# A change to a kernel

A Trainium2 kernel in Tile for eight cores. Each change is traced through the code before it is run; then its result is given, and at the end why.

## The inputs

From the reference program:

~~~python
kernel_name = 'mk_prb_d1_jaxref_r8_58dbd1'
~~~

The reference program's inputs, by name, type and shape, before any split over the cores:

~~~text
L0_attn_x: bfloat16 [16, 512, 128]
L0_attn_ln_g: bfloat16 [128]
L0_attn_ln_b: bfloat16 [128]
L0_attn_Wq: bfloat16 [128, 128]
L0_attn_bq: bfloat16 [128]
L0_attn_Wk: bfloat16 [128, 128]
L0_attn_bk: bfloat16 [128]
L0_attn_Wv: bfloat16 [128, 128]
L0_attn_bv: bfloat16 [128]
L0_ffn_router_w: bfloat16 [8, 128]
L0_ffn_expert_bias: bfloat16 [8]
L0_ffn_w1: bfloat16 [8, 256, 128]
L0_ffn_w3: bfloat16 [8, 256, 128]
L0_ffn_w2: bfloat16 [8, 128, 256]
L0_ffn_sw1: bfloat16 [2, 256, 128]
L0_ffn_sw3: bfloat16 [2, 256, 128]
L0_ffn_sw2: bfloat16 [2, 128, 256]
~~~

## The kernel

This version passes the check below. Parts that the changes do not touch are left out, as marked.

~~~python
import ml_dtypes
import numpy as np
from concourse import mybir
import concourse.bass as bass
F32 = mybir.dt.float32
BF = mybir.dt.bfloat16
I32 = mybir.dt.int32
U32 = mybir.dt.uint32
AF = mybir.ActivationFunctionType
ALU = mybir.AluOpType
AX = mybir.AxisListType
EPS = 1e-5
SHIFT = 60.0
SAFE_BOUND = 132.0
NT = 23
def input_shard_spec():
    return {"L0_attn_x": (("core_a", "core_b", "hbm"), None, None)}
def _consts():
    p = np.arange(128)
    ident = np.eye(128)
    blockones = (p[:, None] // 8 == np.arange(16)[None, :]).astype(np.float64)
    sel = np.zeros((128, 64))
    for j in range(4):
# ... lines 24 to 31 stand in the diff
    place = np.zeros((128, 4, 128))
    spare = np.zeros((128, 4))
    for i in h:
        place[i, i % 4, spare_row[i]] = 1.0
        spare[spare_row[i], i % 4] = 1.0
    bfc = np.concatenate([bfc, place.reshape(128, 512).astype(ml_dtypes.bfloat16)], axis=1)
    iota = np.tile(np.arange(8, dtype=np.float32)[None, :], (128, 1))
    e = np.arange(8)
# ... lines 40 to 46 stand in the diff
    nc = tc.nc
    out = outs[0]
    x = ins["L0_attn_x"]
# ... lines 50 to 79 stand in the diff
            nc.sync.dma_start(out=dst, in_=src, transpose=True)
        tload(w1s[:].rearrange("p t h -> p (t h)"), ins["L0_ffn_sw1"].rearrange("e h d -> (e h) d"))
        for i, n in enumerate(("L0_attn_Wq", "L0_attn_Wk", "L0_attn_Wv")):
# ... lines 83 to 96 stand in the diff
        vecs = sb.tile([128, 3], BF, name="vecs")
        for i, n in enumerate(("L0_attn_ln_g", "L0_attn_ln_b", "L0_attn_bq")):
            nc.gpsimd.dma_start(out=vecs[:, i : i + 1], in_=ins[n][:].rearrange("(p o) -> p o", o=1))
        bv = sb.tile([128, 128], BF, name="bv")
        nc.gpsimd.dma_start(
            out=bv[:], in_=ins["L0_attn_bv"][:].rearrange("(o p) -> o p", o=1).to_broadcast([128, 128])
        )
        rw_n = sb.tile([8, 128], BF, name="rw_n")
        nc.gpsimd.dma_start(out=rw_n[:], in_=ins["L0_ffn_router_w"][:, :])
        eb = sb.tile([128, 8], BF, name="eb")
        nc.gpsimd.dma_start(
            out=eb[:], in_=ins["L0_ffn_expert_bias"][:].rearrange("(o p) -> o p", o=1).to_broadcast([128, 8])
# ... lines 109 to 115 left out
        def clear_v(b, eng):
            eng.memset(vp[:, b].rearrange("p k h c -> p (k h c)").bitcast(F32), 0.0)
            eng.memset(vp[:, b, :, :, 8:9], 1.0)
# ... lines 119 to 121 left out
        bc = lambda ap, sh: ap.to_broadcast(sh)
        mv = sb.tile([128, 2, 4, 2], F32, name="mv")
        rs = sb.tile([128, 2, 2, 4], F32, name="rs")
        xn = sb.tile([128, 2, 4, 128], BF, name="xn")
# ... lines 126 to 136 left out
        def var_eps(b, kind):
            if kind:
                nc.vector.tensor_scalar(ve[:, b, 1], mv[:, b, :, 1], 1.0 + EPS, EPS * EPS, ALU.mult, ALU.add)
            else:
                nc.vector.tensor_scalar(ve[:, b, 0], mv[:, b, :, 1], EPS, None, ALU.add)
# ... lines 142 to 144 left out
        def norm_rows(b, kind, js=range(4)):
            dst = (xn, xb)[kind]
            for j in js:
                rstd = rs[:, b, kind, j : j + 1]
                if b == 0:
                    nc.vector.tensor_scalar(
                        dst[:, b, j], x_sb[:, b, j], mv[:, b, j, 0:1], rstd, ALU.subtract, ALU.mult
                    )
                else:
                    nc.gpsimd.tensor_scalar(
                        dst[:, b, j], x_sb[:, b, j], rstd, nmr[:, kind, j : j + 1], ALU.mult, ALU.add
                    )
        tps = {}
        def norm_t(b, kind, tag):
            tp = tps[b, kind] = bank(tag, BF, "tp")
            for j in range(4):
                nc.tensor.transpose(tp[:, j * 128 : j * 128 + 128], (xn, xb)[kind][:, b, j], ident)
        def norm_evac(b, kind):
            if kind == 0:
                if b == 0:
                    nc.scalar.activation(xnT[:, b], tps[b, 0][:], AF.Copy)
                else:
                    nc.vector.tensor_copy(xnT[:, b], tps[b, 0][:])
            else:
# ... lines 169 to 194 stand in the diff
            nc.vector.tensor_tensor(ggs[:, b, u], h3[:], ggs[:, b, u], ALU.mult)
        base = sb.tile([128, 2, 4, 128], F32, name="base")
        def shared_w2(b, tag, qts=range(4)):
            fp = bank(tag, name="fp")
            for qt in qts:
                for u in range(4):
                    nc.tensor.matmul(
                        fp[:, qt * 128 : qt * 128 + 128],
                        lhsT=ggs[:, b, u, qt * 128 : qt * 128 + 128],
                        rhs=w2s[:, u % 2, u // 2],
                        start=(u == 0),
                        stop=(u == 3),
# ... lines 207 to 236 stand in the diff
                    engines=[mybir.EngineType.SP],
                    min_val=0,
                    max_val=14,
# ... lines 240 to 250 stand in the diff
            w = 128 * len(tiles(g))
            for h in range(2):
                for i, k in enumerate(tiles(g)):
# ... lines 254 to 273 stand in the diff
            for i, k in enumerate(tiles(g)):
# ... lines 275 to 289 stand in the diff
                nc.gpsimd.indirect_dma_start(
                    out=yg[:, t, c],
                    out_offset=None,
                    in_=y_d[:, :],
                    in_offset=bass.IndirectOffsetOnAxis(ap=s_u[:, c, t : t + 1], axis=0),
                )
        def combine(t):
            for c in range(2):
                bt = base[:, t // 4, t % 4]
                nc.vector.scalar_tensor_tensor(bt, yg[:, t, c], wch[:, c, t : t + 1], bt, ALU.mult, ALU.add)
# ... lines 300 to 308 left out
        def q_part(b, tag):
            pq = bank(tag, name="pq")
            nc.tensor.matmul(pq[:], lhsT=wqkv[:, 0], rhs=xaT[:, b], start=True, stop=True)
            ps["q", b] = pq
        def q_evac(b):
            if b == 0:
                nc.scalar.activation(qT[:, b], ps["q", b][:], AF.Identity, bias=bqs[:], scale=8.0**-0.5)
            else:
                nc.vector.tensor_scalar(qT[:, b], ps["q", b][:], vecs[:, 2:3], 8.0**-0.5, ALU.add, ALU.mult)
        def q_copies(b):
            nc.sync.dma_start(out=qx[:, :, b], in_=qT[:, b].unsqueeze(1).to_broadcast([128, 3, 512]))
        def k_part(b, tag):
            pk = bank(tag, name="pk")
            nc.tensor.matmul(pk[:], lhsT=wqkv[:, 1], rhs=xaT[:, b], start=True, stop=True)
            ps["k", b] = pk
        def k_evac(b):
            nc.vector.tensor_scalar(
                kT[:, b], ps["k", b][:], 1.0, 0.0, ALU.mult, ALU.add, accum_out=nkb[:, b : b + 1]
            )
            nc.vector.tensor_scalar(nkb[:, b : b + 1], nkb[:, b : b + 1], -1.0 / 512, None, ALU.mult)
        def k_centre(b):
            eng = nc.vector
            eng.tensor_scalar(kc[:, b], kT[:, b], 1.0, nkb[:, b : b + 1], ALU.mult, ALU.add)
        def k_mask(b, gs):
            for g in gs:
                if b or g == 0:
                    nc.vector.tensor_scalar(
                        kg[:, g, b], kT[:, b], nkb[:, b : b + 1], kmask[:, g : g + 1], ALU.add, ALU.mult
                    )
                else:
                    nc.gpsimd.tensor_scalar(kg[:, g, b], kc[:, b], kmask[:, g : g + 1], 0.0, ALU.mult, ALU.add)
        def v_part(b, tag):
            pv = psB.tile([128, 4, 128], F32, name="pv", tag=tag)
            for kt in range(4):
                nc.tensor.matmul(
                    pv[:, kt], lhsT=xaT[:, b, kt * 128 : kt * 128 + 128], rhs=wqkv[:, 2], start=True, stop=True
                )
            ps["v", b] = pv
        def v_evac(b):
            nc.vector.tensor_tensor(
                vp[:, b, :, :, 0:8],
                ps["v", b][:].rearrange("p k (h d) -> p k h d", d=8),
                bc(bv[:].rearrange("p (h d) -> p h d", d=8).unsqueeze(1), [128, 4, 16, 8]),
                ALU.add,
            )
        rt = {}
        def router_a(tag):
            rp = bank(tag, BF, "rp")
            nc.tensor.transpose(rp[:, 0:8], rw_n[:], ident[0:8, 0:8])
            rt["rwT"] = sb.tile([128, 8], BF, name="rwT")
            nc.vector.tensor_copy(rt["rwT"][:], rp[:, 0:8])
        def router_mm(tag):
            rwT = rt["rwT"]
            lp = rt["lp"] = psB.tile([128, 9, 8], F32, name="lp", tag=tag)
# ... lines 363 to 366 left out
        def router_steps():
            lp = rt["lp"]
# ... lines 369 to 371 left out
            yield
# ... lines 373 to 375 left out
            nc.vector.tensor_tensor(t1[:], bc(mu, S), bc(ls[:, 8:9], S), ALU.mult)
            yield
            nc.vector.tensor_tensor(lg[:], ls[:, 0:8], t1[:], ALU.subtract)
            yield
            nc.vector.tensor_tensor(
                lg[:].rearrange("p (b j) e -> p b j e", b=2),
                lg[:].rearrange("p (b j) e -> p b j e", b=2),
                bc(rs[:, :, 0].unsqueeze(3), [128, 2, 4, 8]),
                ALU.mult,
            )
            yield
            nc.vector.tensor_tensor(lg[:], lg[:], bc(eb[:].unsqueeze(1), S), ALU.add)
            yield
            mx = sb.tile(S, F32, name="mx")
            ix = sb.tile(S, U32, name="ix")
            for t in range(8):
                nc.vector.max(mx[:, t], lg[:, t])
            yield
            df = rt["df"] = sb.tile([128, 8], F32, name="df")
# ... lines 395 to 397 left out
            yield
            oh = sb.tile([128, 2, 8, 8], F32, name="oh")
            iota = iota8.unsqueeze(1)
            nc.vector.tensor_tensor(oh[:, 0], bc(iota, S), bc(ix[:, :, 0:1], S), ALU.is_equal)
            nc.vector.tensor_tensor(oh[:, 1], bc(iota, S), bc(ix[:, :, 1:2], S), ALU.is_equal)
            m = sb.tile([128, 64], BF, name="m")
            flat = lambda ap: ap.rearrange("p t e -> p (t e)")
            nc.vector.tensor_tensor(m[:], flat(oh[:, 0]), flat(oh[:, 1]), ALU.add)
            yield
            rk = bank(rt["tag"], name="rk")
# ... lines 408 to 413 left out
            nc.tensor.matmul(rk[:, 0:64], lhsT=before, rhs=m[:], start=True, stop=False, skip_group_check=True)
# ... lines 415 to 420 left out
            nc.vector.tensor_scalar(nq[:], rk[:, 64:72], 1.0 / 128, None, ALU.mult)
            yield
            c88 = sb.tile(S, F32, name="c88")
            nc.vector.tensor_tensor(c88[:], bc(iota8.unsqueeze(1), S), bc(nq[:].unsqueeze(2), S), ALU.is_lt)
            te = sb.tile([128, 8], F32, name="te")
            nc.vector.tensor_reduce(te[:], c88[:], op=ALU.add, axis=AX.X)
            yield
            b88 = before8.rearrange("p (e f) -> p e f", e=8)
            nc.vector.tensor_tensor(c88[:], b88, bc(te[:].unsqueeze(1), S), ALU.mult)
            tb = sb.tile([128, 8], F32, name="tb")
            nc.vector.tensor_reduce(tb[:], c88[:], op=ALU.add, axis=AX.X)
            yield
            sl = sb.tile(S, F32, name="sl")
            rk3 = rk[:, 0:64].rearrange("p (t e) -> p t e", e=8)
            nc.vector.scalar_tensor_tensor(sl[:], bc(tb[:].unsqueeze(1), S), 128.0, rk3, ALU.mult, ALU.add)
            nc.vector.tensor_tensor(
                oh[:].rearrange("p c t e -> p c (t e)"),
                oh[:].rearrange("p c t e -> p c (t e)"),
                bc(flat(sl[:]).unsqueeze(1), [128, 2, 64]),
                ALU.mult,
            )
# ... lines 442 to 481 stand in the diff
            E8 = [1, 24, 8]
            nc.vector.tensor_tensor(ce[:], bc(ee[:].unsqueeze(1), E8), bc(iota24[0:1].unsqueeze(2), E8), ALU.is_le)
# ... lines 484 to 503 stand in the diff
            eng.tensor_tensor(sq[:, 0], qT[:, b], qT[:, b], ALU.mult)
            nc.vector.tensor_tensor(sq[:, 1], kc[:, b], kc[:, b], ALU.mult)
        def bound_mm(tag):
            np_ = bank(tag, name="np")[:, 0:128].rearrange("p (t i h) -> p t i h", t=4, i=2)
            for t in range(4):
                for i in range(2):
                    nc.tensor.matmul(
                        np_[:, t, i], lhsT=sq[:, i, t * 128 : t * 128 + 128], rhs=blk, start=True, stop=True
                    )
            bd["np"] = np_
        def bound_a():
            bd["nm"] = wk.tile([128, 32], F32, name="nm")
            nc.vector.tensor_reduce(bd["nm"][:], bd["np"].rearrange("p t i h -> p (i h) t"), op=ALU.max, axis=AX.X)
        def bound_b(tag):
            tp = bank(tag, name="nmT")[0:32, 0:128]
            nc.tensor.transpose(tp, bd["nm"][:], identf)
            bd["cm"] = wk.tile([32, 1], F32, name="cm32")
            nc.vector.tensor_reduce(bd["cm"][:], tp, op=ALU.max, axis=AX.X)
        def bound_c(tag, b):
            rp = bank(tag, name="rowp")[0:1, 0:32]
            nc.tensor.matmul(rp, lhsT=bd["cm"][:], rhs=identf[0:32, 0:32], start=True, stop=True)
            row = wk.tile([1, 32], F32, name="row")
            nc.vector.tensor_copy(row[:], rp)
            nc.vector.tensor_tensor(row[:, 0:16], row[:, 0:16], row[:, 16:32], ALU.mult)
            bm = wk.tile([1, 1], F32, name="bm")
            nc.vector.tensor_reduce(bm[:], row[:, 0:16], op=ALU.max, axis=AX.X)
# ... lines 530 to 533 left out
        def true_max(b):
            for h in range(16):
                j, g = h // 4, h % 4
                r = slice(32 * j, 32 * j + 32)
                for qt in range(4):
                    s2 = bank("m0", name="s2")
# ... lines 540 to 542 left out
                    nc.vector.tensor_reduce(cmx[:, qt, h : h + 1], s2[:], op=ALU.max, axis=AX.X)
            nc.vector.tensor_scalar(cmb[:], cmx[:], -1.0, SHIFT, ALU.mult, ALU.add)
            cp = bank("m0", BF, "cmp")[0:16, :].rearrange("h (q t) -> h q t", q=4)
            for qt in range(4):
                nc.tensor.transpose(cp[:, qt], cmb[:, qt], ident)
            nc.vector.tensor_copy(cmt[:], cp)
            for g in range(4):
                nc.vector.tensor_scalar(kg[:, g, b], kg[:, g, b], spare[:, g : g + 1], None, ALU.add)
                pl = bank("m0", name="pl")
                nc.tensor.matmul(
                    pl[:], lhsT=place[0:16, g], rhs=cmt[:].rearrange("h q t -> h (q t)"), start=True, stop=True
                )
                qd = qT[:, b] if g == 0 else qx[:, g - 1, b]
                nc.vector.scalar_tensor_tensor(qd, qd, kept[:, g : g + 1], pl[:], ALU.mult, ALU.add)
# ... lines 557 to 562 left out
        def scores_half(G, kp, split):
            qp, g = halves(G, kp)
            ss = [psS.tile([128, 2, 4, 2, 64], F32, name="s", tag="S") for _ in range(2)]
            for jps in ((1,), (0,)) if split else ((0, 1),):
# ... lines 567 to 579 left out
                for jp in jps:
                    p = ptiles[G, kp, jp] = pp.tile([128, 2, 4, 128], BF, name="p")
                    nc.scalar.activation(p[:], ss[jp][:].rearrange("k j t q p -> k j t (q p)"), AF.Exp, bias=-SHIFT)
        def redo_scores(G, kp):
            b, qh, g = groups[G]
            for j in range(4):
                r = slice(32 * j, 32 * j + 32)
                s1 = bank("m0", name="s1")
# ... lines 588 to 598 left out
        def scores(G, kp, split=False):
            b, qh, g = groups[G]
            if G >= 12:
                scores_half(G, kp, split)
                return
            ss = [psS.tile([128, 2, 2, 256], F32, name="s", tag="S") for _ in range(2)]
            for jps in ((1,), (0,)) if split else ((0, 1),):
                for k2 in range(2):
                    kt = 2 * kp + k2
                    for jp in jps:
                        for j in (2 * jp, 2 * jp + 1):
                            r = slice(32 * j, 32 * j + 32)
                            nc.tensor.matmul(
                                ss[j // 2][:, j % 2, k2],
                                lhsT=kg[r, g, b, kt * 128 : kt * 128 + 128],
                                rhs=QG(g, b, slice(qh * 256, qh * 256 + 256), r),
                                start=True,
                                stop=True,
                            )
                for jp in jps:
                    ptiles[G, kp, jp] = pp.tile([128, 2, 2, 256], BF, name="p")
                    nc.scalar.activation(ptiles[G, kp, jp][:], ss[jp][:], AF.Exp, bias=-SHIFT)
        def weighted(G, kp, jps=(0, 1)):
            b, qh, g = groups[G]
            if kp == 0 and 0 in jps:
                avt[G] = psB.tile([128, 512], F32, name="av", tag="m0")
            av = avt[G]
# ... lines 626 to 654 left out
        def av_evac(G, cols=slice(0, 256)):
            avss[G] = wk.tile([128, 256], BF, name="avs")
            nc.vector.tensor_copy(avss[G][:, cols], avt[G][:, cols])
        def finish_half(G, tag, kps=(0, 1)):
# ... lines 659 to 661 left out
            ypb = psB.tile([128, 512], F32, name="yp", tag=tag)
            yp = ypb[r, 0 : 128 * n].rearrange("p (k q c) -> p k q c", k=n, q=2)
            for i, kp in enumerate(kps):
                for q in range(2):
                    c = 128 * kp + 64 * q
                    nc.tensor.matmul(yp[:, i, q], lhsT=avss[G][:, c : c + 64], rhs=sel, start=True, stop=True)
            normalize(ypb, r, g, n)
        def normalize(ypb, r, g, n, between=None):
            yp = ypb[r, 0 : 128 * n].rearrange("p (k j c) -> p k j c", k=n, c=16)
            rc = wk.tile([128, 2, 8], F32, name="rch")
            nc.vector.reciprocal(rc[r, 0:n], yp[:, :, :, 8])
            if between:
                between()
            nc.vector.tensor_tensor(
                yall[r, 1, 2:4].rearrange("p q j g d -> p g (q j) d")[:, g : g + n],
                yp[:, :, :, 0:8],
                bc(rc[r, 0:n].unsqueeze(3), [r.stop - r.start, n, 8, 8]),
                ALU.mult,
# ... lines 680 to 692 left out
        def finish(G, tag="m1"):
            if G >= 12:
                finish_half(G, tag)
                return
            b, qh, g = groups[G]
            avs = avss.pop(G)
            ypb = psB.tile([128, 512], F32, name="yp", tag=tag)
            yp = ypb[:, 0:128].rearrange("p (q j c) -> p q j c", q=2, j=4)
            for q in range(2):
                nc.tensor.matmul(
                    yp[:, q].rearrange("p j c -> p (j c)"),
                    lhsT=avs[:, q * 128 : q * 128 + 128],
                    rhs=sel,
                    start=True,
                    stop=True,
                )
            rc = wk.tile([128, 2, 4], F32, name="rc")
            nc.vector.reciprocal(rc[:], yp[:, :, :, 8])
            qs = slice(2 * qh, 2 * qh + 2)
            nc.vector.tensor_tensor(
                yall[:, b, qs, :, g], yp[:, :, :, 0:8], bc(rc[:].unsqueeze(3), [128, 2, 4, 8]), ALU.mult
            )
        def last_add(qp, g0, g1):
            r = slice(64 * qp, 64 * qp + 64)
            merge = lambda ap: ap[r, 1, 2:4].rearrange("p q j g d -> p (q j) (g d)")[:, :, 8 * g0 : 8 * g1]
            nc.vector.tensor_tensor(
                merge(outt),
                merge(yall),
                base[r, 1, 2:4].rearrange("p q (j e) -> p (q j) e", j=4)[:, :, 8 * g0 : 8 * g1],
                ALU.add,
            )
        every = sb.tile([128, 4, 8, 256], BF, name="every")
        def send(c, r=slice(0, 128)):
            b, qh = c // 2, c % 2
            qs = slice(2 * qh, 2 * qh + 2)
            src = outt[r, b, qs].rearrange("p q j g d -> p (q j g d)")
            if c < 3:
                nc.vector.tensor_tensor(
                    src,
                    yall[:, b, qs].rearrange("p q j g d -> p (q j g d)"),
                    base[:, b, qs].rearrange("p q d -> p (q d)"),
                    ALU.add,
                )
            got = every[r, c]
            name = "s%d_%d" % (c, r.start)
            with tc.collective(replica_groups=[list(range(8))], shared_outs=[got], sems=1, stream=name) as cc:
                (recv,) = cc.sems
                inc = cc.remote_dma_broadcast_einops(got, src, remote_sem=recv, repeat="R p f -> S p R f")
                cc.wait_inc(recv, inc, acquire=[got])
            ov = out.rearrange("(r b) (p h f) d -> b h p r (f d)", b=2, p=128, h=2)[b, qh, r]
            half = ov.shape[0] // 2
            for h in (slice(0, half), slice(half, 2 * half)):
                nc.sync.dma_start(out=ov[h], in_=got[h])
        def send_last():
            rs_ = [slice(64, 88), slice(88, 128)]
            src = [outt[r, 1, 2:4].rearrange("p q j g d -> p (q j g d)") for r in rs_]
            got = [every[r, 3] for r in rs_]
# ... lines 750 to 760 left out
        A, B = "m0", "m1"
        with tc.manual_schedule(engines={E.PE, E.Activation, E.DVE, E.Pool, E.SP}):
            def keep_warm(n, pool, tag):
                wm = pool.tile([128, 512], F32, name="wm", tag=tag)
                for i in range(n):
                    nc.tensor.matmul(
                        wm[:].rearrange("p (a c) -> p a c", a=4),
                        lhsT=onesb[:],
                        rhs=onesb[:].unsqueeze(1).to_broadcast([128, 4, 128]),
                        start=True,
                        stop=True,
# ... lines 772 to 777 stand in the diff
                aggr(0, j - 1)
            aggr(0, 3)
            var_eps(0, 0)
            var_eps(0, 1)
            merged = lambda t, b: t[:, b].rearrange("p k j -> p (k j)")
            nc.scalar.activation(merged(rs, 0), merged(ve, 0), AF.Sqrt)
            nc.scalar.activation(warm[:, 1:2], warm[:, 0:1], AF.Silu)
# ... lines 785 to 787 left out
            norm_t(0, 1, A)
            norm_rows(0, 0)
            norm_t(0, 0, B)
            norm_evac(0, 1)
            norm_evac(0, 0)
            nc.vector.tensor_scalar(bqs[:], vecs[:, 2:3], 8.0**-0.5, None, ALU.mult)
            k_part(0, A)
            q_part(0, "S")
            q_evac(0)
            k_evac(0)
# ... lines 798 to 804 stand in the diff
            shared_h1(0, 1)
            squares(0)
            k_mask(0, (1,))
            stat(1, 1)
            stat(1, 2)
            aggr(1, 0)
            stat(1, 3)
# ... lines 812 to 817 left out
            scores(0, 0)
            router_a(B)
            bound_mm(A)
            bound_a()
            router_mm(B)
            bound_b(A)
            rt["tag"] = B
            R = router_steps()
            step = lambda: next(R)
            step()
            bound_c(A, 0)
            step()
            scores(0, 1)
            nc.vector.scalar_tensor_tensor(
                nmr[:], rs[:, 1], -1.0, bc(mv[:, 1, :, 0].unsqueeze(1), [128, 2, 4]), ALU.mult, ALU.mult
            )
# ... lines 834 to 840 stand in the diff
            v_part(0, A)
            step()
            step()
            scores(1, 0)
            step()
            v_evac(0)
            step()
            step()
            scores(1, 1)
            router_th()
            def redo_if_unsafe(b, spec):
                v = nc.values_load(flag[0:1, b : b + 1], min_val=0, max_val=1)
                with tc.If(v == 0):
                    true_max(b)
                    for G in spec:
                        for kp in range(2):
                            redo_scores(G, kp)
            redo_if_unsafe(0, (0, 1))
            def av(G):
# ... lines 860 to 971 stand in the diff
            yp2 = psB.tile([128, 512], F32, name="yp2", tag=B)
            weighted_direct(yp2, 0, 0)
            weighted_direct(yp2, 0, 1)
            finish_half(14, A)
            yp3 = psS.tile([128, 512], F32, name="yp3", tag="S")
            weighted_direct(yp3, 1, 0)
# ... lines 978 to 982 left out
~~~

## The check

Each version is built for the chip and then run in the instruction-level simulator with its race detector on. The run must end, and the outputs must be finite and agree with the reference within bounds. A version can fail by a data race, a semaphore race, a deadlock, NaN or inf, wrong values, a read of memory that it has not written, or a refusal by the build. The simulator fills memory that was never written with NaN and refuses most reads of bytes that still belong to an earlier tile. Tile gives a tile its slot at its first write; tiles of one tag take their slots in the order in which the code first writes them, while other ready work may be reordered; a deadlock over slots is found when the kernel is built. The race detector takes semaphore waits and drains, with what follows from them, as order. Queue order serves between TensorE's matmuls and transposes, except in the row-tile case below; on another engine it does not order a compute instruction's write after an earlier compute instruction's read, whatever the distance. It also counts as data races, when nothing orders them, two engines on one PSUM bank and 32-partition quadrant, reads included; two matmuls from different row tiles of one tiling mode into one bank and quadrant; and two Pool instructions in which different Q7 cores both read or both write the same 16 partitions, the cores being counted from each operand's start partition. A wait on an engine's compute instruction covers its earlier compute instructions. Most reads of SBUF or PSUM bytes last written under another tensor's name are refused, padding included.

## Change 1, to the kernel above

~~~diff
--- before.py
+++ after.py
@@ -24,8 +24,7 @@
         for c in range(9):
             sel[32 * j + c, 16 * j + c] = 1.0
     before = (p[:, None] < p[None, :]).astype(np.float64)
-    row = np.tile(p[None, :].astype(np.float64), (128, 1))
-    bfc = np.concatenate([ident, blockones, sel, before, row], axis=1).astype(ml_dtypes.bfloat16)
+    bfc = np.concatenate([ident, blockones, sel, before], axis=1).astype(ml_dtypes.bfloat16)
     mk = (p[:, None] % 32 // 8 == np.arange(4)[None, :]).astype(np.float32)
     h = np.arange(16)
     spare_row = 32 * (h // 4) + 8 * ((h % 4 + 1) % 4)
@@ -40,7 +39,7 @@
     before8 = np.tile((e[None, :] < e[:, None]).astype(np.float32).reshape(1, 64), (128, 1))
     iota24 = np.tile(np.arange(24, dtype=np.float32)[None, :], (128, 1))
     fc = np.concatenate(
-        [mk, iota, np.eye(128), spare, 1.0 - spare, before8, p[:, None], iota24], axis=1
+        [mk, iota, np.eye(128), spare, 1.0 - spare, before8, iota24], axis=1
     ).astype(np.float32)
     return bfc, fc
 def kernel(tc, ins, outs):
@@ -50,30 +49,31 @@
     bfc_np, fc_np = _consts()
     bfc_d = nc.inline_tensor(bfc_np, name="bf_consts")
     fc_d = nc.inline_tensor(fc_np, name="f_consts")
-    xn_d = nc.dram_tensor("xn_dram", [1024, 128], BF)
+    xs_d = nc.dram_tensor("xs_dram", [128 * NT, 128], BF)
     y_d = nc.dram_tensor("y_dram", [128 * NT, 128], F32)
     with tc.sbuf_pool(name="sb", bufs=1) as sb, tc.sbuf_pool(name="work", bufs=2) as wk, tc.sbuf_pool(
-        name="pp", bufs=15
-    ) as pp, tc.sbuf_pool(name="wp", bufs=4) as wpool, tc.sbuf_pool(name="gp", bufs=3) as gp, tc.psum_pool(name="psS", bufs=3) as psS, tc.psum_pool(name="psB", bufs=1) as psB:
+        name="pp", bufs=12
+    ) as pp, tc.psum_pool(name="psS", bufs=3) as psS, tc.psum_pool(name="psB", bufs=1) as psB:
         x_sb = sb.tile([128, 2, 4, 128], BF, name="x_sb")
         for b in range(2):
             nc.sync.dma_start(out=x_sb[:, b], in_=x[b].rearrange("(p j) d -> p j d", p=128))
-        bfc = sb.tile([128, 976], BF, name="bfc")
+        bfc = sb.tile([128, 848], BF, name="bfc")
         nc.scalar.dma_start(out=bfc[:, 0:208], in_=bfc_d[:, 0:208])
-        fc = sb.tile([128, 237], F32, name="fc")
+        fc = sb.tile([128, 236], F32, name="fc")
         ident, blk, sel = bfc[:, 0:128], bfc[:, 128:144], bfc[:, 144:208]
-        before, row128 = bfc[:, 208:336], bfc[:, 336:464]
-        before8, pcol, iota24 = fc[:, 148:212], fc[:, 212:213], fc[:, 213:237]
-        place = bfc[:, 464:976].rearrange("p (g m) -> p g m", g=4)
+        before = bfc[:, 208:336]
+        before8, iota24 = fc[:, 148:212], fc[:, 212:236]
+        place = bfc[:, 336:848].rearrange("p (g m) -> p g m", g=4)
         spare, kept = fc[:, 140:144], fc[:, 144:148]
         kmask, iota8, identf = fc[:, 0:4], fc[:, 4:12], fc[:, 12:140]
         w1s = sb.tile([128, 4, 128], BF, name="w1s")
         w3s = sb.tile([128, 4, 128], BF, name="w3s")
         w2s = sb.tile([128, 2, 2, 128], BF, name="w2s")
         wcat = sb.tile([128, 3, 16, 128], BF, name="wcat")
-        xg = sb.tile([128, 24, 128], BF, name="xg")
-        w2r = xg[:, 0:16].rearrange("p (a e) d -> p a e d", a=2)
-        wts = {}
+        gg = sb.tile([128, 6, 2, 512], BF, name="gg")
+        w2r = gg[:, 0:2].rearrange("p g a t -> p (g a t)").rearrange("p (a e d) -> p a e d", a=2, d=128)
+        wt = sb.tile([128, 6, 4, 3, 2, 128], BF, name="wt")
+        wts = [wt[:, g] for g in range(6)]
         xrT = sb.tile([128, 2, 512], BF, name="xrT")
         wqkv = sb.tile([128, 3, 128], BF, name="wqkv")
         def tload(dst, src):
@@ -83,14 +83,14 @@
             nc.sync.dma_start(out=wqkv[:, i], in_=ins[n][:, :])
         tload(xrT[:].rearrange("p b t -> p (b t)"), x.rearrange("b t d -> (b t) d"))
         nc.sync.dma_start(out=fc[:], in_=fc_d[:, :])
-        nc.sync.dma_start(out=bfc[:, 208:464], in_=bfc_d[:, 208:464])
+        nc.sync.dma_start(out=bfc[:, 208:336], in_=bfc_d[:, 208:336])
         def late_loads():
             tload(wcat[:, 0].rearrange("p t h -> p (t h)"), ins["L0_ffn_w1"].rearrange("e h d -> (e h) d"))
             tload(wcat[:, 1].rearrange("p t h -> p (t h)"), ins["L0_ffn_w3"].rearrange("e h d -> (e h) d"))
             tload(w2r.rearrange("p a e d -> p a (e d)"), ins["L0_ffn_w2"].rearrange("e d h -> (e d) h"))
             for a in range(2):
                 nc.sync.dma_start(out=wcat[:, 2].rearrange("p (e a) d -> p a e d", a=2)[:, a], in_=w2r[:, a])
-            nc.sync.dma_start(out=bfc[:, 464:976], in_=bfc_d[:, 464:976])
+            nc.sync.dma_start(out=bfc[:, 336:848], in_=bfc_d[:, 336:848])
         def small_loads():
             tload(w3s[:].rearrange("p t h -> p (t h)"), ins["L0_ffn_sw3"].rearrange("e h d -> (e h) d"))
             tload(w2s[:].rearrange("p a e d -> p a (e d)"), ins["L0_ffn_sw2"].rearrange("e d h -> (e d) h"))
@@ -169,26 +169,13 @@
                 nc.vector.tensor_scalar(xaT[:, b], tps[b, 1][:], vecs[:, 0:1], vecs[:, 1:2], ALU.mult, ALU.add)
         def bank(tag, dtype=F32, name="bk"):
             return (psS if tag == "S" else psB).tile([128, 512], dtype, name=name, tag=tag)
-        scr = sb.tile([128, 2048], BF, name="scr")
         ggs = sb.tile([128, 2, 4, 512], BF, name="ggs")
-        th = scr[:].bitcast(F32).rearrange("p (a t) -> p a t", a=2)
-        opened = []
-        def open_gate(dst, hp, w):
-            nc.scalar.activation(th[:, :, 0:w], hp[:, :, 0:w], AF.Tanh, scale=0.5)
-            opened.append((dst, hp, w))
-        def shut_gate():
-            for dst, hp, w in opened:
-                nc.vector.scalar_tensor_tensor(dst, th[:, :, 0:w], 1.0, hp[:, :, 0:w], ALU.add, ALU.mult)
-            opened.clear()
         def shared_h1(b, pair):
             hp = psS.tile([128, 2, 512], F32, name="hp", tag="S")
             u = 2 * pair
             for i in range(2):
                 nc.tensor.matmul(hp[:, i], lhsT=w1s[:, u + i], rhs=xnT[:, b], start=True, stop=True)
-            if b == 0:
-                nc.scalar.activation(ggs[:, b, u : u + 2], hp[:], AF.Silu)
-            else:
-                open_gate(ggs[:, b, u : u + 2], hp, 512)
+            nc.scalar.activation(ggs[:, b, u : u + 2], hp[:], AF.Silu)
         def shared_h3(b, u, tag):
             h3 = bank(tag, name="h3")
             nc.tensor.matmul(h3[:], lhsT=w3s[:, u], rhs=xnT[:, b], start=True, stop=True)
@@ -207,30 +194,34 @@
                     )
             bv_ = base[:, b].rearrange("p q d -> p (q d)")
             xv = x_sb[:, b].rearrange("p q d -> p (q d)")
-            if b == 0:
-                nc.vector.tensor_tensor(bv_, fp[:], xv, ALU.add)
-            else:
-                nc.vector.scalar_tensor_tensor(bv_, fp[:], 0.5, xv, ALU.mult, ALU.add)
-        idx = sb.tile([128, 24], U32, name="idx")
+            nc.vector.tensor_tensor(bv_, fp[:], xv, ALU.add)
         s_u = sb.tile([128, 2, 8], U32, name="s_u")
         wch = sb.tile([128, 2, 8], F32, name="wch")
         ek = sb.tile([1, 24], I32, name="ek")
-        xgT, ggr = {}, {}
-        gg1 = sb.tile([128, 2, 512], BF, name="gg1")
-        ysb = sb.tile([128, 512], F32, name="ysb")
+        xgT = sb.tile([128, 6, 4, 128], BF, name="xgT")
+        ysb = sb.tile([128, 2, 512], F32, name="ysb")
         yg = wcat[:, 0:2].rearrange("p m u d -> p (m u d)").bitcast(F32).rearrange("p (t c d) -> p t c d", t=8, c=2)
         def tiles(g):
             return range(4 * g, min(4 * g + 4, NT))
-        def dispatch(g):
-            for k in tiles(g):
-                nc.gpsimd.indirect_dma_start(
-                    out=xg[:, k],
-                    out_offset=None,
-                    in_=xn_d[:, :],
-                    in_offset=bass.IndirectOffsetOnAxis(ap=idx[:, k : k + 1], axis=0),
+        def blank():
+            zero = sb.tile([128, 128], BF, name="zero")
+            nc.gpsimd.memset(zero[:].bitcast(F32), 0.0)
+            nc.sync.dma_start(
+                out=xs_d[:, :].rearrange("(a p) d -> p a d", p=128), in_=zero[:].unsqueeze(1).to_broadcast([128, NT, 128])
+            )
+        sent = []
+        def dispatch(t):
+            for c in range(2):
+                i = nc.gpsimd.indirect_dma_start(
+                    out=xs_d[:, :],
+                    out_offset=bass.IndirectOffsetOnAxis(ap=s_u[:, c, t : t + 1], axis=0),
+                    in_=xn[:, t // 4, t % 4],
+                    in_offset=None,
                 )
+                for o in sent:
+                    tc.declare_no_dep(i.ins, o.ins, reason="every (token, choice) has a slot of its own")
+                sent.append(i)
         def fetch(g):
-            wts[g] = wpool.tile([128, 4, 3, 2, 128], BF, name="wt")
             for i, k in enumerate(tiles(g)):
                 v = nc.values_load(
                     ek[0:1, k : k + 1],
@@ -240,11 +231,12 @@
                     skip_runtime_bounds_check_because="clamped to 7 and doubled when computed",
                 )
                 nc.sync.dma_start(out=wts[g][:, i], in_=wcat[:, :, bass.ds(v, 2)])
-        def turn(g):
-            n = len(tiles(g))
-            xgT[g] = gp.tile([128, 4, 128], BF, name="xgT")
+        def turn(g0, g1):
+            a0, a1 = 4 * g0, min(4 * g1, NT)
             nc.sync.dma_start(
-                out=xgT[g][:, 0:n], in_=xg[:, 4 * g : 4 * g + n].rearrange("p a d -> p (a d)"), transpose=True
+                out=xgT[:, g0:g1].rearrange("p g a s -> p (g a s)")[:, 0 : 128 * (a1 - a0)],
+                in_=xs_d[128 * a0 : 128 * a1, :],
+                transpose=True,
             )
         def routed_h1(g):
             hp = psS.tile([128, 2, 512], F32, name="hp", tag="S")
@@ -254,20 +246,19 @@
                     nc.tensor.matmul(
                         hp[:, h, 128 * i : 128 * i + 128],
                         lhsT=wts[g][:, i, 0, h],
-                        rhs=xgT[g][:, i],
+                        rhs=xgT[:, g, i],
                         start=True,
                         stop=True,
                     )
-            ggr[g] = gg1
-            open_gate(ggr[g][:, :, 0:w], hp, w)
+            nc.scalar.activation(gg[:, g, :, 0:w], hp[:, :, 0:w], AF.Silu)
         def routed_h3(g, h, tag):
             h3 = bank(tag, name="h3")
             w = 128 * len(tiles(g))
             for i, k in enumerate(tiles(g)):
                 nc.tensor.matmul(
-                    h3[:, 128 * i : 128 * i + 128], lhsT=wts[g][:, i, 1, h], rhs=xgT[g][:, i], start=True, stop=True
+                    h3[:, 128 * i : 128 * i + 128], lhsT=wts[g][:, i, 1, h], rhs=xgT[:, g, i], start=True, stop=True
                 )
-            nc.vector.tensor_tensor(ggr[g][:, h, 0:w], h3[:, 0:w], ggr[g][:, h, 0:w], ALU.mult)
+            nc.vector.tensor_tensor(gg[:, g, h, 0:w], h3[:, 0:w], gg[:, g, h, 0:w], ALU.mult)
         def routed_w2(g, tag):
             yp = bank(tag, name="y")
             n = len(tiles(g))
@@ -275,15 +266,16 @@
                 for h in range(2):
                     nc.tensor.matmul(
                         yp[:, 128 * i : 128 * i + 128],
-                        lhsT=ggr[g][:, h, 128 * i : 128 * i + 128],
+                        lhsT=gg[:, g, h, 128 * i : 128 * i + 128],
                         rhs=wts[g][:, i, 2, h],
                         start=(h == 0),
                         stop=(h == 1),
                     )
-            nc.vector.tensor_copy(ysb[:, 0 : 128 * n], yp[:, 0 : 128 * n])
+            ys = ysb[:, g % 2]
+            nc.vector.tensor_copy(ys[:, 0 : 128 * n], yp[:, 0 : 128 * n])
             nc.sync.dma_start(
                 out=y_d[512 * g : 512 * g + 128 * n, :].rearrange("(a p) d -> p a d", p=128),
-                in_=ysb[:, 0 : 128 * n].rearrange("p (a d) -> p a d", d=128),
+                in_=ys[:, 0 : 128 * n].rearrange("p (a d) -> p a d", d=128),
             )
         def collect(t):
             for c in range(2):
@@ -442,40 +434,8 @@
             sf = sb.tile([128, 16], F32, name="sf")
             nc.vector.tensor_reduce(sf[:], oh[:].rearrange("p c t e -> p (c t) e"), op=ALU.add, axis=AX.X)
             yield
-            su = s_u[:].rearrange("p c t -> p (c t)")
-            nc.vector.tensor_copy(su, sf[:])
-            au = sb.tile([128, 16], U32, name="au")
-            nc.vector.tensor_scalar(au[:], su, 7, None, ALU.logical_shift_right)
-            af = sb.tile([128, 16], F32, name="af")
-            nc.vector.tensor_copy(af[:], au[:])
-            bf = sb.tile([128, 16], F32, name="bf")
-            nc.vector.scalar_tensor_tensor(bf[:], af[:], -128.0, sf[:], ALU.mult, ALU.add)
-            yield
-            oa = sb.tile([128, 2, 8, 24], BF, name="oa")
-            A = [128, 16, 24]
-            oa3 = oa[:].rearrange("p c t a -> p (c t) a")
-            nc.vector.tensor_tensor(oa3, bc(iota24.unsqueeze(1), A), bc(af[:].unsqueeze(2), A), ALU.is_equal)
-            pa = sb.tile([128, 16, 2, 24], BF, name="pa")
-            nc.vector.tensor_scalar(pa[:, :, 0], oa3, pcol, None, ALU.mult)
-            for c in range(2):
-                nc.vector.tensor_tensor(
-                    pa[:, 8 * c : 8 * c + 8, 1], oa[:, c], bc(iota8.unsqueeze(2), [128, 8, 24]), ALU.mult
-                )
-            yield
-            ob = scr[:].rearrange("p (i b) -> p i b", b=128)
-            for i in range(16):
-                eng = nc.vector if i < 11 else nc.gpsimd
-                eng.tensor_scalar(ob[:, i], row128, bf[:, i : i + 1], None, ALU.is_equal)
-            yield
-            ik = bank(rt["tag"], name="ik")
-            for i in range(16):
-                nc.tensor.matmul(
-                    ik[:, 0:48],
-                    lhsT=ob[:, i],
-                    rhs=pa[:, i].rearrange("p h a -> p (h a)"),
-                    start=(i == 0),
-                    stop=(i == 15),
-                )
+            nc.vector.tensor_copy(s_u[:].rearrange("p c t -> p (c t)"), sf[:])
+            yield
             ee = sb.tile([1, 8], F32, name="ee")
             nc.vector.tensor_tensor(ee[:], tb[0:1], te[0:1], ALU.add)
             ce = sb.tile([1, 24, 8], F32, name="ce")
@@ -484,20 +444,17 @@
             ef = sb.tile([1, 24], F32, name="ef")
             nc.vector.tensor_reduce(ef[:], ce[:], op=ALU.add, axis=AX.X)
             nc.vector.tensor_scalar(ek[:], ef[:], 7.0, 2.0, ALU.min, ALU.mult)
-            ih = sb.tile([128, 24], F32, name="ih")
-            nc.vector.tensor_scalar(ih[:], ik[:, 24:48], 128.0, None, ALU.mult)
-            nc.vector.tensor_tensor(idx[:], ih[:], ik[:, 0:24], ALU.add)
             yield
         def router_th():
             th = rt["th"] = sb.tile([128, 8], F32, name="th")
             nc.scalar.activation(th[:], rt["df"][:], AF.Tanh, scale=0.5)
         def router_weights():
             th = rt["th"]
-            nc.vector.tensor_scalar(wch[:, 0], th[:], 0.25, 0.25, ALU.mult, ALU.add)
-            nc.vector.tensor_scalar(wch[:, 1], th[:], -0.25, 0.25, ALU.mult, ALU.add)
+            nc.vector.tensor_scalar(wch[:, 0], th[:], 0.5, 0.5, ALU.mult, ALU.add)
+            nc.vector.tensor_scalar(wch[:, 1], th[:], -0.5, 0.5, ALU.mult, ALU.add)
         yall = sb.tile([128, 2, 4, 4, 4, 8], F32, name="yall")
         flag = sb.tile([1, 2], I32, name="flag")
-        sq = scr[:, 0:1024].rearrange("p (i t) -> p i t", i=2)
+        sq = gg[:, 5]
         bd = {}
         def squares(b):
             eng = nc.vector if b else nc.gpsimd
@@ -772,6 +729,7 @@
                     )
             keep_warm(10, psS, "S")
             clear_v(1, nc.gpsimd)
+            blank()
             stat(0, 0)
             for j in range(1, 4):
                 stat(0, j)
@@ -798,7 +756,6 @@
             q_copies(0)
             k_mask(0, (0,))
             small_loads()
-            nc.sync.dma_start(out=xn_d[0:512, :].rearrange("(j p) d -> p j d", p=128), in_=xn[:, 0])
             late_loads()
             k_centre(0)
             shared_h1(0, 0)
@@ -834,7 +791,6 @@
             step()
             step()
             norm_rows(1, 0)
-            nc.sync.dma_start(out=xn_d[512:1024, :].rearrange("(j p) d -> p j d", p=128), in_=xn[:, 1])
             k_mask(0, (2, 3))
             norm_rows(1, 1)
             step()
@@ -860,112 +816,130 @@
                 weighted(G, 0)
                 weighted(G, 1)
                 av_evac(G)
-            h1_at = {5: 0, 6: 1, 7: 2, 8: 3, 9: 4, 10: 5}
-            h3_at = {G + 1: g for G, g in h1_at.items()}
-            w2_at = {G + 2: g for G, g in h1_at.items()}
-            late = False
-            for G in range(2, 16):
+            for G in range(2, 8):
                 scores(G, 0)
                 if G == 2:
                     step()
                     step()
                     step()
+                    for t in range(8):
+                        dispatch(t)
+                    step()
+                    router_weights()
                     av(0)
-                    step()
-                    step()
+                    for g in range(5):
+                        fetch(g)
+                    for g in (0, 2, 4):
+                        turn(g, g + 2)
+                    fetch(5)
                 else:
                     if G == 3:
-                        step()
                         finish(1, A)
-                        dispatch(0)
-                        fetch(0)
-                        dispatch(1)
                     av(G - 1)
-                if G == 3:
-                    norm_t(1, 1, B)
-                    norm_evac(1, 1)
-                    router_weights()
-                if G == 4:
-                    q_part(1, B)
-                    q_evac(1)
-                    q_copies(1)
-                    for gg in range(2, 6):
-                        dispatch(gg)
-                    turn(0)
-                    fetch(1)
-                    turn(1)
-                    fetch(2)
-                    turn(2)
-                if G == 5:
-                    bound_b(B)
-                    fetch(3)
-                if G == 6:
-                    norm_t(1, 0, B)
-                    norm_evac(1, 0)
-                if G == 7:
-                    turn(3)
-                if G in w2_at:
-                    routed_w2(w2_at[G], B)
-                if G == 14:
-                    shared_w2(0, B)
-                if G == 15:
-                    shared_w2(1, B)
-                shut_gate()
-                if G == 12:
-                    for t in range(8):
-                        collect(t)
-                scores(G, 1, split=late)
-                late = False
-                if G == 2:
-                    av(1)
-                    finish(0, A)
-                elif G < 15:
-                    finish(G - 1, A)
                 if G == 3:
                     k_part(1, B)
                     k_evac(1)
                 if G == 4:
+                    norm_t(1, 0, B)
+                    norm_evac(1, 0)
+                    k_mask(1, (0, 1))
+                if G == 5:
+                    bound_b(B)
+                    shared_h3(0, 1, B)
+                if G == 6:
+                    shared_h3(0, 2, B)
+                if G == 7:
+                    v_part(1, B)
+                    v_evac(1)
+                scores(G, 1)
+                if G == 7:
+                    redo_if_unsafe(1, ())
+                if G == 2:
+                    av(1)
+                    finish(0, A)
+                    norm_t(1, 1, B)
+                    norm_evac(1, 1)
+                else:
+                    finish(G - 1, A)
+                if G == 3:
+                    q_part(1, B)
+                    q_evac(1)
                     k_centre(1)
                     squares(1)
+                if G == 4:
                     bound_mm(B)
                     bound_a()
+                    shared_h3(0, 0, B)
+                    k_mask(1, (2, 3))
                 if G == 5:
-                    k_mask(1, (0, 1))
                     bound_c(B, 1)
                 if G == 6:
-                    v_part(1, A)
-                    v_evac(1)
-                    k_mask(1, (2, 3))
+                    shared_h3(0, 3, B)
                 if G == 7:
-                    redo_if_unsafe(1, ())
-                if G in h3_at:
-                    routed_h3(h3_at[G], 0, B)
-                    routed_h3(h3_at[G], 1, B)
-                if G in (7, 8):
-                    fetch(G - 3)
-                    turn(G - 3)
-                if G in h1_at:
-                    routed_h1(h1_at[G])
-                    late = True
-                if G in (11, 12):
-                    shared_h1(1, G - 11)
-                    late = True
-                for b, u in {3: (), 4: (), 12: ((0, 0), (0, 1), (1, 0)), 13: ((0, 2), (0, 3), (1, 1)),
-                             14: ((1, 2), (1, 3))}.get(G, ()):
-                    shared_h3(b, u, B)
-                if G == 14:
-                    combine(0)
-                    combine(1)
-                    send(0)
+                    shared_w2(0, B)
+            routed_h1(0)
+            routed_h1(1)
+            routed_h1(2)
+            av(7)
+            finish(7, A)
+            routed_h3(0, 0, B)
+            routed_h3(0, 1, A)
+            routed_h1(3)
+            routed_h3(1, 0, B)
+            routed_h3(1, 1, A)
+            shared_h1(1, 0)
+            routed_h1(4)
+            routed_w2(0, B)
+            routed_h3(2, 0, A)
+            shared_h1(1, 1)
+            routed_h1(5)
+            routed_h3(2, 1, B)
+            routed_w2(1, A)
+            routed_h3(3, 0, B)
+            routed_h3(3, 1, A)
+            scores(8, 0)
+            routed_w2(2, B)
+            routed_h3(4, 0, A)
+            routed_h3(4, 1, B)
+            scores(8, 1)
+            routed_w2(3, A)
+            routed_h3(5, 0, B)
+            routed_h3(5, 1, A)
+            scores(9, 0)
+            routed_w2(4, B)
+            av(8)
+            routed_w2(5, B)
+            for t in range(8):
+                collect(t)
+            for G in range(9, 16):
+                if G > 9:
+                    scores(G, 0)
+                    av(G - 1)
+                    if G == 12:
+                        shared_w2(1, B)
+                    if G in (10, 11):
+                        shared_h3(1, 2 * (G - 10), B)
+                    if G == 13:
+                        combine(0)
+                        combine(1)
+                        send(0)
+                    if G == 14:
+                        combine(4)
+                        combine(5)
+                        send(2)
+                scores(G, 1)
+                if G < 15:
+                    finish(G - 1, A)
+                if G in (10, 11):
+                    shared_h3(1, 2 * (G - 10) + 1, B)
+                if G == 13:
                     combine(2)
                     combine(3)
                     send(1)
-                if G == 15:
-                    combine(4)
-                    combine(5)
-                    send(2)
+                if G == 14:
                     combine(6)
                     combine(7)
+                if G == 15:
                     last_add(0, 0, 4)
                     send(3, slice(0, 64))
             last = slice(64, 128)
~~~

### Trace

1. The diff, in order.
- `_consts`: `row` leaves `bfc` and `p[:, None]` leaves `fc`.
- Pools: `xn_d` becomes `xs_d` [2944,128]; `pp` goes from 15 to 12; `wp` and `gp` go. `xg` goes; `gg` [128,6,2,512] holds `w2r`; `wt` holds six groups.
- Loads: the column ranges of `bfc` move.
- Gates: `scr`, `open_gate` and `shut_gate` go; Silu replaces tanh; the 0.5 in `shared_w2` goes.
- Routing: `blank` and a scatter `dispatch(t)` with `declare_no_dep` replace the gather; `turn(g0, g1)` reads `xs_d`; `ysb` gets two halves.
- Router: the index inversion goes; `wch` uses 0.5; `sq` moves to `gg[:, 5]`.
- Body: the two stores to `xn_d` go, `blank()` is added.
- Main loop: split into G = 2..7, a routed block, and G = 9..15.

2. Constants. `bfc` is 128+16+64+128+512 = 848 columns, so `before` is 208:336 and `place` 336:848. `fc` is 4+8+128+4+4+64+24 = 236, with `before8` at 148:212 and `iota24` at 212:236. Slices and loads agree, and no printed line uses `row128` or `pcol` any more. Closed.

3. `w2r`. `gg[:, 0:2]` has 2·2·512 = 2048 elements per partition, which is 2·8·128. It is read by the DMAs into `wcat[:, 2]` long before `routed_h1(0)` writes `gg[:, 0]`; both go under the name `gg`, so the access history orders them. `sq = gg[:, 5]` is [128,2,512], the shape `squares` and `bound_mm` index, and is last read in G = 4, before `routed_h1(5)`. Closed.

4. Scale of the gates. The old form gave (tanh+1)·h, twice Silu, hence 0.25 and 0.5. Silu gives one times, and `wch` becomes 0.5·(1 ± tanh(df/2)), the two sigmoid weights. `shared_w2` drops its 0.5 for b = 1. The values agree.

5. Scatter. Each scatter sends 128 rows of `xn[:, t // 4, t % 4]` to rows `s_u[:, c, t]`. At most 16+7 = 23 tiles are needed, so rows stay below 2944 and each (token, choice) has its own slot. `blank` fills the unused slots. The Trainium skill asks for unique indices within one DMA; rank plus expert base gives that. Does the removed edge lose the order after `blank`? The edge is dropped only between scatters; the first still depends on `blank`, and the others issue behind it on Pool. `turn` is not named in any dropped edge. Whether the dependency history keeps every scatter is not printed; no finding.

6. `turn`. (0,2) covers rows 0:1024, (2,4) 1024:2048, (4,6) 2048:2944, which is 896 columns. Flat column g·512+a·128+s equals the slot row. The dtype is bf16 and the target SBUF, issued from SP like the other transposes. Group 5 has tiles 20 to 22 and w = 384, and every later read stops at 384. Closed.

7. Router steps. Ten `step()` calls are printed before the loop. Visible yields up to the one after `sf` come to 12, `s_u` ends at the 13th, `ek` at the 14th. The loop calls three steps, then `dispatch`, then a fourth, then `fetch`. So `s_u` exists at `dispatch` and `ek` at `fetch`. The old code had 16 yields and six calls; the counts fit. Closed.

8. `p` slots. At `scores(2, 0)` the live tiles are 4+4+2 = 10, within 12. `av(0)` frees four before `scores(2, 1)`. Later, 7's four are freed by `av(7)`; `scores(8, 0)`, `scores(8, 1)` and `scores(9, 0)` make six before `av(8)`. No slot cycle. PSUM stays at 3·2 + 2 = 8 banks, and each `m0`/`m1` tile in the routed block is evacuated in the call that fills it. SBUF growth is about 12 KiB; the total cannot be formed.

9. Shared expert and sends. For b = 0, h3 runs at G = 4, 5, 6, 6 and w2 at 7. For b = 1, `shared_h3` covers u = 0,1 at G = 10 and u = 2,3 at G = 11, and w2 is at 12. Combines start at 13, after `collect`. `finish(8, A)` in G = 9 follows `av(8)`. Closed.

10. Batch 1 preparation, call by call. Old G = 4 had `q_part(1, B)`, `q_evac(1)`, `q_copies(1)`. New G = 2 has `norm_t(1, 1, B)` and its evacuation; G = 3 has `k_part`, `k_evac`, then `q_part(1, B)`, `q_evac(1)`, `k_centre(1)`, `squares(1)`; G = 4 has the xn transposes and all four masks; G = 7 has `v_part`, `v_evac`. The line `q_copies(1)` is among the removed lines and is not among the added ones. `q_copies(0)` remains. Is `qx[:, :, 1]` written elsewhere?

11. Writers of `qx`: `q_copies(b)` writes `qx[:, :, b]` from `qT[:, b]`. The only other printed writer is `true_max`, `nc.vector.scalar_tensor_tensor(qd, qd, kept..., pl[:], ...)`, which sits under `tc.If(v == 0)` and reads the same bytes first. `q_evac(1)` writes only `qT[:, 1]`. So after the change no printed line gives `qx[:, :, 1]` a first value.

12. Readers: `scores` uses `rhs=QG(g, b, ...)`. `QG` itself is left out, but `true_max` names the pair it stands for: `qd = qT[:, b] if g == 0 else qx[:, g - 1, b]`. Masks for b = 1 are built for g = 0..3, and the last groups write `yall[r, 1, 2:4]` with a varying g, so groups with b = 1 and g > 0 exist. The first such score matmul, among G = 8 onward, streams `qx[r, g - 1, 1]`. Could Tile refuse or order this? The tile has its slot from `q_copies(0)`, so there is no slot to wait for. `qx` is one tensor with b = 0 written and b = 1 not.

13. Weighing. Steps 2 to 9 close, apart from the unseen history of the scatters in step 5, which is only possible. Step 12 holds on every schedule: never-written SBUF, NaN-filled, is read by a matmul. NaN in the scores would follow from it, so the read is the first event. The forecast is a failure by a read of memory never written, with NaN as its visible form if the read itself is let through.

Verdict before the run: it reads memory that it has not written, or goes out of bounds (chance of passing: 4 in 100).

### Result

The version read memory that it had not written, or went out of bounds.

~~~text
concourse.bass_interp.WorkerFailure: Worker process crashed during simulation: 1 (exit code 1), 2 (exit code 1), 3 (exit code 1), 4 (exit code 1), 5 (exit code 1), 6 (exit code 1), 7 (exit code 1), 8 (exit code 1)
Worker 1 raised RuntimeError: Attempt to read data for sbuf tensor qx_169 (id: 44) accessed memory that's uninitialized
(The other workers' errors are in this exception's `raised`, and on stderr.)
~~~

## Trying a fix

Steps 10 to 12 found it: the message's uninitialized SBUF tensor `qx_169` is `qx`, whose `[:, :, 1]` lost its writer with `q_copies(1)`. All eight workers stop alike. The repair restores that call directly after `q_evac(1)`, the new place where `qT[:, 1]` becomes complete.

~~~diff
--- before.py
+++ after.py
@@ -865,4 +865,5 @@
                     q_part(1, B)
                     q_evac(1)
+                    q_copies(1)
                     k_centre(1)
                     squares(1)
~~~

The copy fills all three planes of `qx[:, :, 1]` during G = 3, before the conditional rewrite at G = 7 and the likely first readers from G = 8 on. It waits on SP behind the fetches and turns of G = 2, none of which needs it, so no cycle appears; no tile or slot is added. The remaining risk is a fault the crash hid, chiefly the scatters freed by `declare_no_dep` and the SBUF total, which built already. Chance of passing: 86 in 100.

The patched version passed the check.

The run confirms that one restored `q_copies(1)` removes the uninitialized read, and the check shows no second fault behind it; it was not run on a chip. The patch cures the fault and gives up nothing the change set out to do; the code shows no other place to mend. "All eight workers stop alike" says too much: all eight exit with code 1, but only worker 1's error is printed. The first readers from G = 8 on rest on left-out lines, as the "likely" in the try says.

## Why change 1 failed

The deciding rule, no read before a first write, comes from the check: it fails a read of memory that the version has not written. Before the change, `q_copies(1)` after `q_evac(1)` in G = 4 met it, ahead of the batch 1 scores.

On a chip (not run) nothing would supply those queries: whatever those SBUF bytes held would enter the scores and spoil batch 1's attention output. This follows from the code.

The trace in hindsight. The forecast was right, by the real cause. Step 10 decided it; step 11 ruled out other printed writers, and step 12 inferred the readers.

Step 8 is false in "SBUF growth is about 12 KiB": added tiles come to 57600 bytes per partition (`gg`, `wt`, `xgT`, the second half of `ysb`, `zero`), removed ones to 49028, a net 8572 bytes, about 8.4 KiB before padding. The verdict did not rest on it.

Step 12 inferred `QG`, which is left out, from `qd`, and the groups, also left out, from the batch 1 masks and the writes to `yall[r, 1, 2:4]`. Step 5's doubt about the scatters is settled for the simulator: the patched version keeps the same `declare_no_dep` lines and passed, so it has no failure there.

To carry over. When a change moves the per-batch preparation calls to other iterations, list each helper with each batch index before and after, and for any call that is gone find what else writes its buffer slice before the first read.
